# A change to a kernel

A Trainium2 kernel in raw Bass. Each change is traced through the code before it is run; then its result is given, and at the end why.

## The inputs

From the reference program:

~~~python
kernel_name = 'mk_decoder_preln_d2_seqx_r4_f2d535'
~~~

The reference program's inputs, by name, type and shape:

~~~text
x: float32 [8, 256, 256]
ctx_1024: float32 [8, 256, 256]
mask_SxS2_ik0: int32 [256, 256]
L0_attn_W_Q: float32 [256, 1024]
L0_attn_b_Q: float32 [1024]
L0_attn_W_K: float32 [256, 256]
L0_attn_b_K: float32 [256]
L0_attn_W_V: float32 [256, 256]
L0_attn_b_V: float32 [256]
L0_attn_sink_scalars: float32 [64]
L0_attn_v_nulls: float32 [4, 256]
L0_attn_W_O: float32 [4, 256, 256]
L0_attn_W_O_bias: float32 [4, 256]
L0_xattn_Wq: float32 [256, 256]
L0_xattn_bq: float32 [256]
L0_xattn_Wk: float32 [256, 256]
L0_xattn_bk: float32 [256]
L0_xattn_Wv: float32 [256, 256]
L0_xattn_bv: float32 [256]
L0_xattn_scale: float32 [1, 1, 256]
L0_ffn_Wq: float32 [16, 64, 256]
L0_ffn_Wk: float32 [16, 64, 256]
L0_ffn_Wv: float32 [8, 64, 256]
L0_ffn_Ws: float32 [16, 8, 256]
L0_ffn_Wd: float32 [16, 8, 256]
L0_ffn_Wo: float32 [8, 256, 64]
L1_attn_context: float32 [2, 512, 192]
L1_attn_Wq: float32 [256, 1024]
L1_attn_Wk: float32 [192, 1024]
L1_attn_Wv: float32 [192, 1024]
L1_attn_Wout: float32 [1024, 256]
L1_attn_bout: float32 [256]
L1_xattn_w_q: float32 [256, 1024]
L1_xattn_w_k: float32 [256, 1024]
L1_xattn_w_v: float32 [256, 1024]
L1_xattn_out_w: float32 [256, 1024]
L1_xattn_out_b: float32 [256]
L1_ffn_w_in: float32 [1024, 256]
L1_ffn_w_out: float32 [256, 512]
L1_ffn_w1: float32 [1024, 256]
L1_ffn_w2: float32 [8, 256, 512]
L1_ffn_wg: float32 [2, 256]
L1_ffn_we: float32 [8, 256]
L1_ffn_gb: float32 [2]
L1_ffn_eb: float32 [8]
~~~

## The kernel

This version passes the check below. Parts that the changes do not touch are left out, as marked.

~~~python
# ... lines 1 to 4 stand in the diff
from concourse import mybir
F32 = mybir.dt.float32
I32 = mybir.dt.int32
F32R = mybir.dt.float32r
ALU = mybir.AluOpType
ACT = mybir.ActivationFunctionType
AX = mybir.AxisListType
P = 128
B, T, D = 8, 256, 256
TILES = B * T // P
TT = T // P
CC = D // P
LN_EPS = 1e-5
class Scope:
# ... lines 19 to 22 left out
    def sb(self, name, shape, dtype=F32):
        return self.stack.enter_context(self.nc.sbuf_tensor(f"{self.prefix}_{name}", shape, dtype))
    def sem(self, name):
        handle = Scope.semaphores.enter_context(self.nc.semaphore(f"{self.prefix}_{name}"))
        Scope.of_stage.append(handle)
        return handle
    def sems(self, name, n):
        return [self.sem(f"{name}{i}") for i in range(n)]
class Steps:
    def __init__(self, eng, sem, base=0, per=None):
        self.eng, self.sem, self.base, self.per, self.n = eng, sem, base, per, 0
    def did(self, instruction):
        instruction.then_inc(self.sem, 1)
        self.n += 1
    def wait(self):
        self.eng.wait_ge(self.sem, self.base + self.n)
    def link(self, instruction):
        self.did(instruction)
        self.wait()
    def end(self):
        assert self.per is None or self.n == self.per, (self.n, self.per)
def alone(eng, sem, value, passed):
    eng.wait_ge(sem, value)
    eng.sem_inc(passed, 1)
# ... lines 47 to 50 left out
HERE, AHEAD, OLD = "new", "ahead", "old"
def wait(eng, sem, value):
    if not isinstance(value, int) or value > 0:
        eng.wait_ge(sem, value)
def wait_alone(eng, sem, value, passed):
    if not isinstance(value, int) or value > 0:
        alone(eng, sem, value, passed)
# ... lines 58 to 64 left out
def units(b, lag, new, old, count=16):
    for j in range(count):
        v = j - lag
        yield (v % count, b * count + v) if (new if v >= 0 else old) else None
# ... lines 69 to 74 left out
        self.runs = 0
        self.own, self.variance_ready, self.std_ready = s.sem("own"), s.sem("variance_ready"), s.sem("std_ready")
        self.normalised, self.transposed, self.copied = (s.sems(n, TT) for n in ("normalised", "transposed", "copied"))
def normalise(nc, norm, x_all, xnT_all, ident, psum, loads, loaded):
    with ExitStack() as stack:
# ... lines 80 to 99 left out
        def _(dve):
# ... lines 101 to 104 left out
            step.wait()
# ... lines 106 to 111 left out
            with dve.Fori(0, B) as b:
                for t in range(TT):
                    dve.wait_ge(transposed[t], b0 + b)
                    tile = b * TT + t
                    dve.tensor_scalar(xn[:, t, :], x_all[:, bass.ds(tile, 1), :], rstd[:, bass.ds(tile, 1)],
                                      shift[:, bass.ds(tile, 1)], ALU.mult, ALU.add).then_inc(normalised[t], 1)
# ... lines 118 to 127 left out
        def _(act):
            act.wait_ge(variance_ready, run + 1)
            act.activation(std[:], mean_var[:, :, 1], ACT.Sqrt, bias=eps[:, 0:1]).then_inc(std_ready, 1)
            with act.Fori(0, B) as b:
                for t in range(TT):
                    act.wait_ge(transposed[t], b0 + b + 1)
# ... lines 134 to 158 stand in the diff
        wq, wqs = s.sb("wq", [P, CC, BR * D]), s.sb("wqs", [P, CC, BR * D])
        wk, wks, wv = s.sb("wk", [P, CC, D]), s.sb("wks", [P, CC, D]), s.sb("wv", [P, CC, D])
        wo = s.sb("wo", [P, BR * CC, D])
        bq = s.sb("bq", [P, 2, 8])
        bk = s.sb("bk", [P, 2, CC])
# ... lines 164 to 170 stand in the diff
        bo = s.sb("bo", [P, BR, D])
        ln_quarter = s.sb("ln_quarter", [P, 1])
        xnT = s.sb("xnT", [P, CC, T])
        rot = [s.sb(f"rot{i}", [P, 2, T]) for i in range(2)]
# ... lines 175 to 190 stand in the diff
        projected, v_done, norm_done, turn_done, out_done = (
            s.sem(n) for n in ("projected", "v_done", "norm_done", "turn_done", "out_done"))
        rot_made, v_taken, norm_taken, turn_taken, out_taken = (
# ... lines 194 to 202 stand in the diff
        x_biased = s.sem("x_biased")
        consts, passed, own = s.sem("consts"), s.sem("passed"), s.sem("own_setup")
# ... lines 205 to 211 stand in the diff
        normalise(nc, norm, x_all, xnT_all, ident, psum, loads, loaded)
        block = stack.enter_context(nc.Block())
# ... lines 214 to 217 left out
                sp.dma_start(xnT[:], xnT_all[:, bass.ds(b, 1), :, :]).then_inc(v_x_here, 16)
# ... lines 219 to 242 stand in the diff
                    for sem, value in spare_free:
                        wait(pe, sem, value)
                    if kind in "qk":
                        g = 0 if when == AHEAD else 1
                        lo = i * P if kind == "k" else (2 * i + g) * P
                        for v, weights in enumerate((wk, wks) if kind == "k" else (wq, wqs)):
# ... lines 249 to 252 left out
                        spare_free = [(rot_made, rotations(b, kind, i, when) + 1)]
                    elif kind == "v":
# ... lines 255 to 260 left out
                        spare_free = [(v_taken, bb + 1)]
                    elif kind == "norm":
                        pe.wait_ge(ksq_ready, bb + 1)
                        for g in range(CC):
                            ins = pe.matmul(spare[:, g * T:(g + 1) * T], same_head[:], ksq[:, g, :], start=True, stop=True)
# ... lines 266 to 272 stand in the diff
                        ins.then_inc(regrouped, 1)
                        spare_free = [(regroup_taken, bb * REGROUPS + i + 1)]
                    elif kind == "turn":
# ... lines 276 to 282 left out
                        spare_free = [(turn_taken, bb * 4 + i + 1)]
                    else:
                        for t in range(TT):
                            for k in range(8):
# ... lines 287 to 313 stand in the diff
            act.preload_act_table_set("natural_log_exp_and_others")
            act.wait_ge(consts, 1)
            def body(b, new, ahead, old):
                exists = {HERE: new, AHEAD: ahead, OLD: old}
                def take_turned(kind, i, when):
                    if kind == "turn":
                        act.wait_ge(turn_done, (b - 1) * 4 + i + 1)
# ... lines 321 to 374 stand in the diff
                            alone(pool, rot_made, r + 1, passed)
# ... lines 376 to 382 stand in the diff
                                wait_alone(pool, knormed, b + 1, passed)
# ... lines 384 to 404 stand in the diff
                            heads = slice(4 * q4, 4 * q4 + 4)
                            alone(pool, regroup_taken, bb * REGROUPS + i + 1, passed)
                            wait_alone(pool, turn_done, bb * 4, passed)
                            by_t = ctx[:].rearrange("p (r t) h d -> p r t h d", t=TT)
                            c4 = ctxn[:].rearrange("p t (r h) d -> p t r h d", r=BR)
# ... lines 410 to 413 left out
                            alone(pool, null_added, n4 + 1, passed)
                            alone(pool, inverted, n4 + 1, passed)
                            for t in range(TT):
                                inv = total[:].rearrange("p (r t) h -> p r t h", t=TT)[:, :, t, heads]
# ... lines 418 to 424 stand in the diff
        @block.vector
        def _(dve):
            dve.wait_ge(loaded, 16 * len(loads))
# ... lines 428 to 434 stand in the diff
            step.did(dve.tensor_tensor(vnull[:], vnull[:], by_head.unsqueeze(3).to_broadcast([P, BR, NH, DH]), ALU.mult))
            step.link(dve.tensor_tensor(bo[:, 0:2, :], bo[:, 0:2, :], bo[:, 2:4, :], ALU.add))
            step.link(dve.tensor_tensor(bo[:, 0, :], bo[:, 0, :], bo[:, 1, :], ALU.add))
            dve.tensor_scalar(bo[:, 0, :], bo[:, 0, :], 1.0 / BR, None, ALU.mult).then_inc(consts, 1)
            dve.wait_ge(consts, 1)
            def take_from_spare(b, kind, i, when):
                bb = b + 1 if when == AHEAD else b
                if kind in "qk":
                    r = rotations(b, kind, i, when)
                    bias, col = (bk, i) if kind == "k" else (bq, 2 * i + (0 if when == AHEAD else 1))
                    ps = spare.rearrange("p (v t) -> p v t", v=2)
                    dve.wait_ge(projected, r + 1)
                    wait(dve, rotated, r - 1)
                    for v in range(2):
                        ins = dve.scalar_tensor_tensor(rot[i % 2][:, v, :], ps[:, v, :], bias[:, v, col:col + 1],
                                                       rope[:, v, :], ALU.add, ALU.mult)
# ... lines 451 to 457 stand in the diff
                    ins.then_inc(v_taken, 1)
                elif kind == "norm":
                    dve.wait_ge(norm_done, bb + 1)
                    dve.tensor_scalar(ksq[:].rearrange("p g t -> p (g t)"), spare, 1e-6, None, ALU.max).then_inc(norm_taken, 1)
                elif kind == "regroup":
                    bb = b if when == HERE else b - 1
                    q4 = i // 2
                    heads = slice(4 * q4, 4 * q4 + 4)
                    dve.wait_ge(regrouped, bb * REGROUPS + i + 1)
                    wait(dve, null_added, bb * 4)
                    dve.tensor_copy(ctx[:, 4 * (i % 2):4 * (i % 2) + 4, heads, :],
                                    spare.rearrange("p (a h d) -> p a h d", a=4, h=4)[:, :, :, 0:DH + 1])\
                       .then_inc(regroup_taken, 1)
                    if i % 2:
                        n4 = bb * 4 + q4
                        dve.wait_ge(regroup_taken, bb * REGROUPS + i + 1)
                        wait(dve, ctx_ready, bb * 4)
# ... lines 475 to 481 left out
                        dve.reciprocal(total[:, :, heads], total[:, :, heads]).then_inc(inverted, 1)
                elif kind == "out":
                    dve.wait_ge(out_done, b)
                    dve.wait_ge(x_biased, b)
# ... lines 486 to 533 stand in the diff
HEADS_IN_CHUNK = P // (D // XH)
def linear_attention(nc, norm, x_all, xnT_all, ident, psum, a):
    with ExitStack() as stack:
# ... lines 537 to 541 left out
        same_head = s.sb("same_head", [P, P])
        head_mask = s.sb("head_mask", [P, HEADS_IN_CHUNK])
# ... lines 544 to 546 left out
        v1 = s.sb("v1", [P, TT, CC, P + 1])
        KVW = P + HEADS_IN_CHUNK
        kv = s.sb("kv", [P, CC, KVW])
        qT = s.sb("qT", [P, CC, T])
# ... lines 551 to 558 left out
        q_turned, qT_ready, out_ready, out_taken = (s.sem(n) for n in ("q_turned", "qT_ready", "out_ready", "out_taken"))
# ... lines 560 to 574 left out
        def _(pe):
            pe.wait_ge(loaded, 16 * len(loads))
            with pe.Fori(0, B) as b:
                pe.wait_ge(x_here, b * 16 + 16)
                pe.wait_ge(ctx_here, b * 16 + 16)
                pe.wait_ge(out_taken, b)
# ... lines 581 to 605 left out
        def _(act):
# ... lines 607 to 612 left out
            with act.Fori(0, B) as b:
# ... lines 614 to 625 left out
                act.activation(qT[:], psum[:, 4, :].rearrange("p (c t) -> p c t", c=CC), ACT.Copy).then_inc(qT_ready, 1)
        @block.vector
        def _(dve):
# ... lines 629 to 631 left out
            dve.tensor_scalar(scale_e[:], inv_scale[:], CAP, None, ALU.min).then_inc(consts, 1)
# ... lines 633 to 635 left out
            with dve.Fori(0, B) as b:
# ... lines 637 to 640 left out
                bias = lambda v: v[:].unsqueeze(1).to_broadcast([P, TT, D])
# ... lines 642 to 707 left out
SH, SDH, SE = 16, 64, 8
SG = SH * SE
SPAIRS = SH // 2
# ... lines 711 to 728 left out
def last_in_banks(new, ahead, old):
    exists = {HERE: new, AHEAD: ahead, OLD: old}
    last = {}
    for p in range(SPAIRS):
        for kind, i, when, bank in SW_BEFORE.get(p, []) + SW_BETWEEN.get(p, []):
# ... lines 734 to 776 left out
        qT, kT = s.sb("qT", [P, SPAIRS, T]), s.sb("kT", [P, SPAIRS, T])
        WRING = 4
        weights, turned_w = s.sb("weights", [P, WRING, 2, TT, T]), s.sb("turned_w", [P, 2, 2, TT, T])
        negmax, sums = s.sb("negmax", [P, SPAIRS, 2, TT]), s.sb("sums", [P, SPAIRS, 2, TT])
# ... lines 781 to 788 left out
        scored, max_ready, exp_done, inverted, scaled, turned, turned_taken, summed, attn_taken = (
            s.sem(n) for n in ("scored", "max_ready", "exp_done", "inverted", "scaled", "turned", "turned_taken",
                               "summed", "attn_taken"))
        regathered, regather_taken, u_ready, uT_taken, out_ready, out_taken = (
            s.sem(n) for n in ("regathered", "regather_taken", "u_ready", "uT_taken", "out_ready", "out_taken"))
# ... lines 794 to 1102 left out
AH, AD = 8, 128
KEYS, CTX = 1024, 192
# ... lines 1105 to 1113 left out
        kT = [s.sb(f"kT_{part}", [P, AH, KEYS], F32R) for part in ("hi", "lo")]
        qT = [s.sb(f"qT_{part}", [P, AH, T], F32R) for part in ("hi", "lo")]
# ... lines 1116 to 1120 left out
        negmax, sums = s.sb("negmax", [P, U]), s.sb("sums", [P, U])
# ... lines 1122 to 1124 left out
        q_ready, q_high, q_taken, scored, max_ready, exp_done, turned = (
            s.sem(n) for n in ("q_ready", "q_high", "q_taken", "scored", "max_ready", "exp_done", "turned"))
        half_taken = s.sems("half_taken", 2)
        summed, head_taken, own = s.sem("summed"), s.sem("head_taken"), s.sem("own")
        o_turned, o_turned_taken, out_ready, out_taken = (
            s.sem(n) for n in ("o_turned", "o_turned_taken", "out_ready", "out_taken"))
# ... lines 1131 to 1291 left out
CH, CD = 16, 64
PAIRS = CH // 2
# ... lines 1294 to 1309 left out
        qT, kT = ([s.sb(f"{n}_{part}", [P, PAIRS, T], F32R) for part in ("hi", "lo")] for n in ("qT", "kT"))
# ... lines 1311 to 1314 left out
        rowmax, negmax, sums = (s.sb(n, [P, PAIRS, 2, TT]) for n in ("rowmax", "negmax", "sums"))
        oT = s.sb("oT", [P, PAIRS, T])
        loaded, ctx_here, own_setup, passed = (s.sem(n) for n in ("loaded", "ctx_here", "own_setup", "passed"))
        qk_ready, qk_high, qk_taken, v_ready, v_taken = (
            s.sem(n) for n in ("qk_ready", "qk_high", "qk_taken", "v_ready", "v_taken"))
        scored, maxed, max_ready, exp_done, inverted, scaled, turned, turned_taken, summed, oT_ready = (
            s.sem(n) for n in ("scored", "maxed", "max_ready", "exp_done", "inverted", "scaled", "turned",
                               "turned_taken", "summed", "oT_ready"))
        x_biased, out_ready, out_taken, pool_passed = (
            s.sem(n) for n in ("x_biased", "out_ready", "out_taken", "pool_passed"))
# ... lines 1325 to 1530 left out
def experts(nc, norm, x_all, xnT_all, ident, psum, a):
    with ExitStack() as stack:
# ... lines 1533 to 1541 left out
        pair = lambda name, shape: tuple(s.sb(f"{name}_{part}", [P] + shape, F32R) for part in ("hi", "lo"))
        hid_pairs = [pair("w_in", [CC, 2 * HID]), pair("w1", [CC, 2 * HID])]
        out_pairs = [pair("w_out", [KH, D]), pair("w2", [KH, NE * D])]
        half = lambda n: tuple(w[:, n * KH // 2:(n + 1) * KH // 2, :] for w in out_pairs[1])
# ... lines 1546 to 1558 left out
        loaded, x_here, projected, silu_done, hidden_taken = (
            s.sem(n) for n in ("loaded", "x_here", "projected", "silu_done", "hidden_taken"))
        gates_ready, shifted, exp_done, own = s.sem("gates_ready"), s.sem("shifted"), s.sem("exp_done"), s.sem("own")
# ... lines 1562 to 1580 left out
        def _(pe):
            pe.wait_ge(loaded, 16 * len(loads))
            with pe.Fori(0, B) as b:
# ... lines 1584 to 1607 left out
                for t in range(TT):
                    for r in range(NR):
# ... lines 1610 to 1616 left out
                        for k in range(KH):
                            cols = slice(0, D) if r == 0 else slice((r - 1) * 512, r * 512)
# ... lines 1619 to 1646 left out
        def _(dve):
# ... lines 1648 to 1651 left out
            with dve.Fori(0, B) as b:
# ... lines 1653 to 1681 left out
                dve.wait_ge(exp_done, b + 1)
# ... lines 1683 to 1698 left out
                for t in range(TT):
                    R0 = (b * TT + t) * NR
                    x_t = x_all[:, bass.ds(b * TT + t, 1), :].rearrange("p a d -> p (a d)")
                    for r in range(NR):
# ... lines 1703 to 1707 left out
                        for half in range(2):
                            e = 2 * (r - 1) + half
                            dve.wait_ge(routed_taken, R0 + r) if half == 0 else step.wait()
# ... lines 1711 to 1719 left out
def build(nc, inputs, out):
    with ExitStack() as stack:
# ... lines 1722 to 1725 left out
        ident = s.sb("ident", [P, P])
        psum = stack.enter_context(nc.psum_tensor("psum", [P, 8, 512], F32))
        x_loaded, stored = s.sem("x_loaded"), s.sem("stored")
        norm = Norm(Scope(nc, stack, "ln"))
        with nc.Block() as block:
            @block.sync
            def _(sp):
                sp.dma_start(ident[:], inputs["ident"]).then_inc(x_loaded, 16)
# ... lines 1734 to 1761 left out
    return np.ascontiguousarray(np.stack([cos, sin], axis=1))
def _blocks(width):
    i = np.arange(P) // width
    return (i[:, None] == i[None, :]).astype(np.float32)
def _layouts(n):
    half = DH // 2
    plain = np.concatenate([np.arange(0, DH, 2), np.arange(1, DH, 2)])
    swapped = np.roll(plain, half)
    cols = {v: (np.arange(BR * NH)[:, None] * DH + p[None, :]).ravel() for v, p in (("", plain), ("s", swapped))}
    out = {"ident": np.eye(P, dtype=np.float32), "x": n["x"]}
    W, bias = n["L0_attn_W_Q"], n["L0_attn_b_Q"]
    out["a0_wq"], out["a0_wqs"] = W[:, cols[""]], W[:, cols["s"]]
    out["a0_bq"] = np.stack([bias[cols[v]].reshape(8, P).T for v in ("", "s")], axis=1)
    W, bias = n["L0_attn_W_K"], n["L0_attn_b_K"]
    out["a0_wk"], out["a0_wks"] = W[:, cols[""][:D]], W[:, cols["s"][:D]]
    out["a0_bk"] = np.stack([bias[cols[v][:D]].reshape(CC, P).T for v in ("", "s")], axis=1)
    out["a0_wv"], out["a0_bv"] = n["L0_attn_W_V"], n["L0_attn_b_V"]
    out["a0_wo"] = n["L0_attn_W_O"].reshape(BR * D, D)
    out["a0_bo"] = n["L0_attn_W_O_bias"].reshape(-1)
    out["a0_vnull"] = n["L0_attn_v_nulls"].reshape(-1)
# ... lines 1782 to 1792 stand in the diff
    out["f0_wq"], out["f0_wk"] = n["L0_ffn_Wq"].reshape(-1, D).T, n["L0_ffn_Wk"].reshape(-1, D).T
    out["f0_wo"] = n["L0_ffn_Wo"].transpose(0, 2, 1).reshape(-1, D)
    out["f0_rev"] = np.arange(8, 0, -1, dtype=np.float32)
# ... lines 1796 to 1820 left out
~~~

## The check

Each version is built for the chip and then run in the instruction-level simulator with its race detector on. The run must end, and the outputs must be finite and agree with the reference within bounds. A version can fail by a data race, a semaphore race, a deadlock, NaN or inf, wrong values, a read of memory that it has not written, or a refusal by the build. The simulator fills memory that was never written with NaN and refuses most reads of bytes that still belong to an earlier tile.

## Change 1, to the kernel above

~~~diff
--- before.py
+++ after.py
@@ -1,4 +1,5 @@
 from contextlib import ExitStack
+import itertools
 import math
 import numpy as np
 import concourse.bass as bass
@@ -134,25 +135,30 @@
                     act.activation(xnT_all[:, bass.ds(b, 1), :, t * P:(t + 1) * P], psT[:, t, 0:CC, :],
                                    ACT.Copy).then_inc(copied[t], 1)
 BR, NH, DH = 4, 16, 16
-NU = NH
-RING = 8
-K1 = BR * T
-UNIT = BR * T + BR * P
+PAIRS_OF_HEADS, QUADS, SLOTS = NH // 2, NH // 4, 3
+PAIR_RING = 4
+COLS = T + P
+VCOLS = 32
 SILU_SCALE = math.pi / math.sqrt(3.0)
 CAP = 44.0
-SOFTPLUS_LAG, THRESHOLD_LAG, SUM_LAG = 1, 6, 8
-SILU_EVERY, SILU_FROM, SILU_TO = 4, 5, 2
-SPARE = {0: [("regroup", 2, OLD), ("regroup", 3, OLD)], 1: [("q", 0, HERE)], 2: [("q", 1, HERE)],
-         3: [("q", 2, HERE), ("q", 3, HERE)], 4: [("regroup", 4, OLD), ("regroup", 5, OLD)], 5: [("k", 0, AHEAD)],
-         6: [("k", 1, AHEAD)], 7: [("v", 0, HERE)], 8: [("regroup", 6, OLD), ("regroup", 7, OLD)],
-         9: [("norm", 0, AHEAD), ("q", 0, AHEAD)], 10: [("turn", 0, OLD), ("turn", 1, OLD)],
-         11: [("turn", 2, OLD), ("turn", 3, OLD)], 12: [("regroup", 0, HERE), ("regroup", 1, HERE)],
-         13: [("q", 1, AHEAD), ("q", 2, AHEAD)], 14: [("q", 3, AHEAD)], 15: [("out", 0, OLD)]}
+FUTURE = -1e30
+BESIDE_SLOT = {(0, 0): [("q", 0, HERE)], (0, 1): [("q", 1, HERE)], (0, 2): [("q", 2, HERE)],
+               (1, 0): [("q", 3, HERE)], (1, 1): [("regroup", 4, OLD), ("regroup", 5, OLD)], (1, 2): [("k", 0, AHEAD)],
+               (2, 0): [("k", 1, AHEAD)], (2, 1): [("v", 0, HERE)],
+               (3, 0): [("regroup", 6, OLD), ("regroup", 7, OLD)], (3, 1): [("norm", 0, AHEAD)], (3, 2): [("q", 0, AHEAD)],
+               (4, 0): [("q", 1, AHEAD)], (4, 1): [("q", 2, AHEAD)], (4, 2): [("q", 3, AHEAD)],
+               (5, 0): [("turn", 0, OLD)], (5, 1): [("turn", 1, OLD)], (5, 2): [("turn", 2, OLD)],
+               (6, 0): [("turn", 3, OLD)], (6, 1): [("out", 0, OLD)], (6, 2): [("regroup", 0, HERE), ("regroup", 1, HERE)],
+               (7, 0): [("regroup", 2, HERE), ("regroup", 3, HERE)]}
 REGROUPS = 8
 ROTATED = 2 + 2 * BR
 def rotations(b, kind, i, when):
     place = i if when == HERE else 4 + i if kind == "k" else 6 + i
     return b * ROTATED + 6 + place
+def quad_at(b, at, new, old):
+    if at >= 0:
+        return (at, b * QUADS + at) if new else None
+    return (QUADS + at, b * QUADS + at) if old else None
 def attention0(nc, norm, x_all, xnT_all, ident, psum, a):
     with ExitStack() as stack:
         s = Scope(nc, stack, "a0")
@@ -164,7 +170,8 @@
         bv = s.sb("bv", [P, D])
         rope = s.sb("rope", [P, 2, T])
         same_head = s.sb("same_head", [P, P])
-        head_mask = s.sb("head_mask", [P, 8])
+        parity = s.sb("parity", [P, 2])
+        future_f, future, ident_r = s.sb("future_f", [P, P]), s.sb("future", [P, P], F32R), s.sb("ident_r", [P, P], F32R)
         sinks = s.sb("sinks", [P, BR * NH])
         sinks_eps = s.sb("sinks_eps", [P, BR, NH])
         vnull = s.sb("vnull", [P, BR, NH, DH])
@@ -175,16 +182,16 @@
         qT = s.sb("qT", [P, CC, BR, T])
         kT = s.sb("kT", [P, CC, T])
         ksq = s.sb("ksq", [P, CC, T])
-        kT_head = s.sb("kT_head", [P, NH, T])
-        v1 = s.sb("v1", [P, TT, NH, DH + 1])
-        e = s.sb("e", [P, 2, UNIT])
-        w = s.sb("w", [P, RING, UNIT])
+        kT_half = s.sb("kT_half", [P, 2, CC, T])
+        v1 = s.sb("v1", [P, TT, NH, VCOLS])
+        e = s.sb("e", [P, SLOTS, 1024])
+        w = s.sb("w", [P, PAIR_RING, 2, 2, 2, COLS])
         sumT = s.sb("sumT", [P, 2, BR * T])
         ctx = s.sb("ctx", [P, BR * TT, NH, DH + 1])
         total = s.sb("total", [P, BR * TT, NH])
         ctxn = s.sb("ctxn", [P, TT, BR * NH, DH])
         ctxT = s.sb("ctxT", [P, TT, 8, P])
-        psS = [psum[:, 3 * i:3 * i + 3, :].rearrange("p k n -> p (k n)") for i in range(2)]
+        psS = [psum[:, 2 * x:2 * x + 2, :].rearrange("p k n -> p (k n)") for x in range(SLOTS)]
         psO = psum[:, 6, :]
         spare = psum[:, 7, :]
         loaded, v_x_here = s.sem("loaded"), s.sem("v_x_here")
@@ -194,9 +201,9 @@
             s.sem(n) for n in ("rot_made", "v_taken", "norm_taken", "turn_taken", "out_taken"))
         rotated, ksq_ready, ln_k, knorm_ready, knormed, kheads_ready = (
             s.sem(n) for n in ("rotated", "ksq_ready", "ln_k", "knorm_ready", "knormed", "kheads_ready"))
-        scored, exp_done, ln_done, softplus_done, masked, silu_done, weights_done, summed, sums_taken = (
-            s.sem(n) for n in ("scored", "exp_done", "ln_done", "softplus_done", "masked", "silu_done",
-                               "weights_done", "summed", "sums_taken"))
+        scored, exp_done, ln_done, capped, silu_done, weights_done, summed, sums_taken = (
+            s.sem(n) for n in ("scored", "exp_done", "ln_done", "capped", "silu_done", "weights_done", "summed",
+                               "sums_taken"))
         regrouped, regroup_taken = s.sem("regrouped"), s.sem("regroup_taken")
         totalled, inverted, null_added, ctx_ready = (
             s.sem(n) for n in ("totalled", "inverted", "null_added", "ctx_ready"))
@@ -205,7 +212,7 @@
         loads = [(wk[:], chunked(a["wk"])), (wks[:], chunked(a["wks"])), (wv[:], chunked(a["wv"])),
                  (wq[:], chunked(a["wq"])), (wqs[:], chunked(a["wqs"])), (wo[:], chunked(a["wo"])),
                  (bq[:], a["bq"]), (bk[:], a["bk"]), (bv[:], over_partitions(a["bv"], D)),
-                 (rope[:], a["rope"]), (same_head[:], a["same_head"]), (head_mask[:], a["head_mask"]),
+                 (rope[:], a["rope"]), (same_head[:], a["same_head"]), (parity[:], a["parity"]), (future_f[:], a["future"]),
                  (sinks[:], over_partitions(a["sinks"], BR * NH)),
                  (vnull[:].rearrange("p r h d -> p (r h d)"), over_partitions(a["vnull"], BR * D)),
                  (bo[:].rearrange("p r d -> p (r d)"), over_partitions(a["bo"], BR * D))]
@@ -219,24 +226,52 @@
         @block.tensor
         def _(pe):
             pe.wait_ge(loaded, 16 * len(loads))
-            def sum_half(b, unit, half):
-                u, n = unit
-                if u == 0 and half == 0:
+            def score_slot(bb, step, x):
+                n, g = bb * PAIRS_OF_HEADS + step, step // 4
+                if x == 0 and step % 4 == 0:
+                    pe.wait_ge(kheads_ready, bb * 2 + g + 1)
+                    pe.wait_ge(rotated, bb * ROTATED + 6 + 4 * g)
+                if not isinstance(n, int) or n > 0:
+                    pe.wait_ge(capped, (n - 1) * SLOTS + x + 1)
+                heads = [4 * (step // 2) + step % 2 + 2 * h for h in range(2)]
+                rows = [slice(32 * (u % 8 // 2), 32 * (u % 8 // 2) + 32) for u in heads]
+                if x < 2:
+                    for h in range(2):
+                        pe.matmul(psum[:, 2 * x + h, :], kT_half[rows[h], step % 2, g, 0:P], qT[rows[h], g, 2 * x:2 * x + 2, :],
+                                  start=True, stop=False)
+                    for h in range(2):
+                        ins = pe.matmul(psum[:, 2 * x + h, :].rearrange("p (r t) -> p r t", r=2)[:, :, 0:P], ident_r[:],
+                                        future[:].unsqueeze(1).to_broadcast([P, 2, P]), start=False, stop=True)
+                else:
+                    for h, half in ((0, 0), (1, 1), (1, 0), (0, 1)):
+                        pe.matmul(psum[:, 4 + half, h * T:(h + 1) * T], kT_half[rows[h], step % 2, g, P:T],
+                                  qT[rows[h], g, 2 * half:2 * half + 2, P:T], start=True, stop=False)
+                    for half in range(2):
+                        ins = pe.matmul(psum[:, 4 + half, :].rearrange("p (r t) -> p r t", r=4), ident_r[:],
+                                        future[:].unsqueeze(1).to_broadcast([P, 4, P]), start=False, stop=True)
+                ins.then_inc(scored, 1)
+            def sum_half(b, quad, half):
+                k, n = quad
+                if k == 0 and half == 0:
                     pe.wait_ge(v_taken, b + 1)
-                pe.wait_ge(weights_done, n + 1)
+                pe.wait_ge(weights_done, 2 * n + half + 1)
                 wait(pe, sums_taken, 2 * n + half)
-                pe.matmul(psO[0:DH + 1, :], v1[:, 0, u, :], w[:, u % RING, half * 512:(half + 1) * 512],
-                          start=True, stop=False)
-                lo = K1 + half * 256
-                pe.matmul(psO[0:DH + 1, :].rearrange("p (r t) -> p r t", r=2)[:, :, P:T], v1[:, 1, u, :],
-                          w[:, u % RING, lo:lo + 256].rearrange("p (r t) -> p r t", r=2), start=False, stop=True)\
-                  .then_inc(summed, 1)
+                for tile in range(TT):
+                    for h4 in range(4):
+                        branches = w[:, (2 * k + h4 % 2) % PAIR_RING, half, h4 // 2, :, :]
+                        out = psO[VCOLS * h4:VCOLS * h4 + VCOLS, :].rearrange("p (r t) -> p r t", r=2)
+                        cols, to = (slice(0, T), out) if tile == 0 else (slice(T, COLS), out[:, :, P:T])
+                        ins = pe.matmul(to, v1[:, tile, 4 * k + h4, :], branches[:, :, cols], start=(tile == 0),
+                                        stop=(tile == TT - 1))
+                ins.then_inc(summed, 1)
             def body(b, new, ahead, old):
                 exists = {HERE: new, AHEAD: ahead, OLD: old}
                 of = {HERE: b, AHEAD: b + 1, OLD: b - 1}
-                spare_free = [(out_taken, b - 1), (rot_made, b * ROTATED + (6 if new or ahead else 0))]
-                if old:
-                    spare_free.append((regroup_taken, (b - 1) * REGROUPS + 2))
+                spare_free = []
+                if new and not old:
+                    spare_free = [(rot_made, b * ROTATED + 6)]
+                elif old:
+                    spare_free = [(regroup_taken, (b - 1) * REGROUPS + 4)]
                 def pass_through_spare(kind, i, when):
                     nonlocal spare_free
                     bb = of[when]
@@ -266,7 +301,7 @@
                         ins.then_inc(norm_done, 1)
                         spare_free = [(norm_taken, bb + 1)]
                     elif kind == "regroup":
-                        pe.wait_ge(sums_taken, (bb * NU + i // 2 * 4 + 4) * 2)
+                        pe.wait_ge(sums_taken, (bb * QUADS + i // 2) * 2 + i % 2 + 1)
                         for k in range(4):
                             lo = i % 2 * 512 + k * P
                             ins = pe.transpose(spare[:, k * P:(k + 1) * P], sumT[:, i // 2 % 2, lo:lo + P], ident[:])
@@ -287,27 +322,18 @@
                                 ins = pe.matmul(spare[:, t * D:(t + 1) * D], ctxT[:, t, k, :], wo[:, k, :],
                                                 start=(k == 0), stop=(k == 7))
                         ins.then_inc(out_done, 1)
-                for j, summed_unit in enumerate(units(b, SUM_LAG, new, old)):
-                    beside = [item for item in SPARE[j] if exists[item[2]]]
-                    if summed_unit:
-                        sum_half(b, summed_unit, 0)
-                    for kind, i, when in beside[:-1][0:1]:
-                        pass_through_spare(kind, i, when)
-                    if new:
-                        g, n = j // 8, b * NU + j
-                        if j % 8 == 0:
-                            pe.wait_ge(kheads_ready, b * 2 + g + 1)
-                            pe.wait_ge(rotated, b * ROTATED + 6 + 4 * g)
-                        wait(pe, softplus_done, n - 1)
-                        for half in range(2):
-                            pe.matmul(psS[j % 2][:, half * 512:(half + 1) * 512], kT_head[:, j, 0:P],
-                                      qT[:, g, 2 * half:2 * half + 2, :], start=True, stop=True)
-                        pe.matmul(psS[j % 2][:, K1:UNIT], kT_head[:, j, P:T], qT[:, g, :, P:T],
-                                  start=True, stop=True).then_inc(scored, 1)
-                    if summed_unit:
-                        sum_half(b, summed_unit, 1)
-                    for kind, i, when in beside[1:] or beside:
-                        pass_through_spare(kind, i, when)
+                for step in range(PAIRS_OF_HEADS):
+                    quad = quad_at(b, (step - 3) // 2, new, old) if step % 2 else None
+                    for x in range(SLOTS):
+                        for kind, i, when in BESIDE_SLOT.get((step, x), []):
+                            if exists[when]:
+                                pass_through_spare(kind, i, when)
+                        if step < PAIRS_OF_HEADS - 1 and new:
+                            score_slot(b, step + 1, x)
+                        elif step == PAIRS_OF_HEADS - 1 and ahead:
+                            score_slot(b + 1, 0, x)
+                        if quad and x < 2:
+                            sum_half(b, quad, x)
             over_batches(pe, body)
         @block.scalar
         def _(act):
@@ -321,54 +347,52 @@
                         wait(act, out_done, b - 1)
                         act.activation(ctxT[:, i // 2, 4 * (i % 2):4 * (i % 2) + 4, :],
                                        spare.rearrange("p (k n) -> p k n", k=4), ACT.Copy).then_inc(turn_taken, 1)
-                for j in range(NU):
-                    n = b * NU + j
-                    beside = [item for item in SPARE[j] if exists[item[2]]]
-                    for kind, i, when in beside[:-1][0:1]:
-                        take_turned(kind, i, when)
-                    if new:
-                        act.wait_ge(scored, n + 1)
-                        act.activation(e[:, j % 2, :], psS[j % 2], ACT.Exp).then_inc(exp_done, 1)
-                        act.wait_ge(exp_done, n + 1)
-                        act.activation(e[:, j % 2, :], e[:, j % 2, :], ACT.Ln, bias=1.0).then_inc(ln_done, 1)
-                    for kind, i, when in beside[1:] or beside:
-                        take_turned(kind, i, when)
-                    if ahead and j == 9:
-                        act.wait_ge(norm_taken, b + 2)
-                        act.activation(ksq[:], ksq[:], ACT.Ln).then_inc(ln_k, 1)
-                        act.wait_ge(ln_k, b + 2)
-                        act.activation(ksq[:], ksq[:], ACT.Exp, scale=-0.5, bias=ln_quarter[:, 0:1]).then_inc(knorm_ready, 1)
-                    if j % SILU_EVERY == SILU_EVERY - 1:
-                        those = [v for v in range(j - SILU_FROM, j - SILU_TO + 1) if (new if v >= 0 else old)]
-                        if those:
-                            for v in those:
-                                wu = w[:, v % RING, :]
-                                act.wait_ge(masked, b * NU + v + 1)
-                                act.activation(wu, wu, ACT.Silu, scale=SILU_SCALE).then_inc(silu_done, 1)
+                for step in range(PAIRS_OF_HEADS):
+                    for x in range(SLOTS):
+                        n = (b * PAIRS_OF_HEADS + step) * SLOTS + x
+                        if new:
+                            act.wait_ge(scored, n + 1)
+                            act.activation(e[:, x, :], psS[x], ACT.Exp).then_inc(exp_done, 1)
+                            act.wait_ge(exp_done, n + 1)
+                            act.activation(e[:, x, :], e[:, x, :], ACT.Ln, bias=1.0).then_inc(ln_done, 1)
+                        for kind, i, when in BESIDE_SLOT.get((step, x), []):
+                            if exists[when]:
+                                take_turned(kind, i, when)
+                        if ahead and (step, x) == (3, 2):
+                            act.wait_ge(norm_taken, b + 2)
+                            act.activation(ksq[:], ksq[:], ACT.Ln).then_inc(ln_k, 1)
+                            act.wait_ge(ln_k, b + 2)
+                            act.activation(ksq[:], ksq[:], ACT.Exp, scale=-0.5, bias=ln_quarter[:, 0:1]).then_inc(knorm_ready, 1)
+                        quad = quad_at(b, step // 2 - 1, new, old) if (step % 2, x) == (0, 0) else None
+                        if quad:
+                            k, n = quad
+                            act.wait_ge(capped, (n * 2 + 2) * SLOTS)
+                            for half in range(2):
+                                for pair in range(2):
+                                    wu = w[:, (2 * k + pair) % PAIR_RING, half].rearrange("p h r t -> p (h r t)")
+                                    act.activation(wu, wu, ACT.Silu, scale=SILU_SCALE).then_inc(silu_done, 1)
                             act.preload_act_table_set("natural_log_exp_and_others")
             over_batches(act, body)
         @block.gpsimd
         def _(pool):
             pool.wait_ge(consts, 1)
-            def head_rows(g, first, last):
-                for u in range(8 * g + first, 8 * g + last):
-                    ins = pool.tensor_scalar(kT_head[:, u, :], kT[:, g, :], head_mask[:, u % 8:u % 8 + 1], 1.0,
+            def head_rows(g):
+                for odd in range(2):
+                    ins = pool.tensor_scalar(kT_half[:, odd, g, :], kT[:, g, :], parity[:, odd:odd + 1], 1.0,
                                              ALU.mult, ALU.mult)
-                    if u % 8 == 7:
-                        ins.then_inc(kheads_ready, 1)
+                ins.then_inc(kheads_ready, 1)
             def body(b, new, ahead, old):
-                softplus_units = list(units(b, SOFTPLUS_LAG, new, old))
-                for j in range(NU):
-                    if softplus_units[j]:
-                        u, n = softplus_units[j]
-                        alone(pool, softplus_done, n + 1, passed)
-                        for part in (w[:, u % RING, 0:K1].rearrange("p (r t) -> p r t", r=BR)[:, :, 0:P],
-                                     w[:, u % RING, K1:UNIT].rearrange("p (r t) -> p r t", r=BR)):
-                            ins = pool.affine_select(out=part, in_=part, compare_op=ALU.is_ge, fill=0.0, base=0,
-                                                     pattern=[[0, BR], [1, P]], channel_multiplier=-1)
-                        ins.then_inc(masked, 1)
-                    for kind, i, when in SPARE[j]:
-                        if kind in "qk" and (new if when == HERE else ahead):
+                exists = {HERE: new, AHEAD: ahead, OLD: old}
+                per_batch = PAIRS_OF_HEADS * SLOTS
+                for step, x in itertools.product(range(PAIRS_OF_HEADS), range(SLOTS)):
+                    if new and (step, x) == (0, 0):
+                        wait_alone(pool, scored, b * per_batch, passed)
+                        alone(pool, knormed, b + 1, passed)
+                        head_rows(1)
+                    for kind, i, when in BESIDE_SLOT.get((step, x), []):
+                        if not exists[when]:
+                            continue
+                        if kind in "qk":
                             g = 0 if when == AHEAD else 1
                             r = rotations(b, kind, i, when)
                             out = kT[:, i, :] if kind == "k" else qT[:, g, i, :]
@@ -376,7 +400,7 @@
                             if kind == "k":
                                 wait_alone(pool, kheads_ready, b * 2 + 2, passed)
                             else:
-                                wait_alone(pool, scored, b * NU + (8 if when == AHEAD else 0), passed)
+                                wait_alone(pool, scored, (b * 2 + (1 if when == AHEAD else 0)) * per_batch // 2, passed)
                             pool.tensor_tensor(out, rot[i % 2][:, 0, :], rot[i % 2][:, 1, :], ALU.add).then_inc(rotated, 1)
                             if kind == "k":
                                 alone(pool, rotated, r + 1, passed)
@@ -384,21 +408,7 @@
                                 ins = pool.tensor_tensor(ksq[:, i, :], out, out, ALU.mult)
                                 if i == 1:
                                     ins.then_inc(ksq_ready, 1)
-                    if new and j < 4:
-                        if j == 0:
-                            wait_alone(pool, scored, b * NU, passed)
-                            alone(pool, knormed, b + 1, passed)
-                        head_rows(1, 2 * j, 2 * j + 2)
-                    if ahead and j == 10:
-                        alone(pool, knorm_ready, b + 2, passed)
-                        pool.tensor_tensor(kT[:], kT[:], ksq[:], ALU.mult).then_inc(knormed, 1)
-                    if ahead and 11 <= j < 15:
-                        if j == 11:
-                            wait_alone(pool, scored, b * NU + 8, passed)
-                            alone(pool, knormed, b + 2, passed)
-                        head_rows(0, 2 * (j - 11), 2 * (j - 11) + 2)
-                    for kind, i, when in SPARE[j]:
-                        if kind == "regroup" and i % 2 and (new if when == HERE else old):
+                        if kind == "regroup" and i % 2:
                             bb = b if when == HERE else b - 1
                             q4 = i // 2
                             n4 = bb * 4 + q4
@@ -418,7 +428,13 @@
                                 ins = pool.tensor_tensor(c4[:, t, :, heads, :], c4[:, t, :, heads, :],
                                                          inv.unsqueeze(3).to_broadcast([P, BR, 4, DH]), ALU.mult)
                             ins.then_inc(ctx_ready, 1)
-                    if old and j == 12:
+                    if ahead and (step, x) == (3, 2):
+                        alone(pool, knorm_ready, b + 2, passed)
+                        pool.tensor_tensor(kT[:], kT[:], ksq[:], ALU.mult).then_inc(knormed, 1)
+                        wait_alone(pool, scored, (b * 2 + 1) * per_batch // 2, passed)
+                        alone(pool, knormed, b + 2, passed)
+                        head_rows(0)
+                    if old and (step, x) == (5, 0):
                         x_b = x_all[:, bass.ds((b - 1) * TT, TT), :]
                         pool.tensor_tensor(x_b, x_b, bo[:, 0:1, :].to_broadcast([P, TT, D]), ALU.add).then_inc(x_biased, 1)
             over_batches(pool, body)
@@ -428,7 +444,9 @@
             step = Steps(dve, own)
             step.did(dve.memset(ln_quarter[:], math.log(0.25)))
             step.did(dve.memset(v1[:, :, :, DH:DH + 1], 1.0))
-            step.did(dve.memset(sumT[:], 0.0))
+            step.did(dve.memset(v1[:, :, :, DH + 1:VCOLS], 0.0))
+            step.did(dve.tensor_copy(future[:], future_f[:]))
+            step.did(dve.tensor_copy(ident_r[:], ident[:]))
             step.link(dve.tensor_scalar(sinks[:], sinks[:], SILU_SCALE, None, ALU.mult))
             by_head = sinks[:].rearrange("p (r h) -> p r h", r=BR)
             step.did(dve.tensor_scalar(sinks_eps[:], by_head, 1e-6 * SILU_SCALE, None, ALU.add))
@@ -451,7 +469,7 @@
                     ins.then_inc(rot_made, 1)
                 elif kind == "v":
                     dve.wait_ge(v_done, bb + 1)
-                    wait(dve, summed, b * NU * 2)
+                    wait(dve, summed, b * QUADS * 2)
                     for t in range(TT):
                         ins = dve.tensor_tensor(v1[:, t, :, 0:DH], spare[:, t * D:(t + 1) * D].rearrange("p (h d) -> p h d", d=DH),
                                                 bv[:].rearrange("p (h d) -> p h d", d=DH), ALU.add)
@@ -486,48 +504,50 @@
                     x_b = x_all[:, bass.ds((b - 1) * TT, TT), :]
                     dve.scalar_tensor_tensor(x_b, spare.rearrange("p (t d) -> p t d", t=TT), 1.0 / BR, x_b,
                                              ALU.mult, ALU.add).then_inc(out_taken, 1)
+            def take_sums(quad, half):
+                k, n = quad
+                dve.wait_ge(summed, 2 * n + half + 1)
+                if half == 0:
+                    wait(dve, regrouped, (n - 1) * 2)
+                dve.tensor_copy(sumT[:, k % 2, half * 512:(half + 1) * 512], psO).then_inc(sums_taken, 1)
+            def threshold(quad):
+                k, n = quad
+                for half in range(2):
+                    for pair in range(2):
+                        dve.wait_ge(silu_done, n * 4 + half * 2 + pair + 1)
+                        for h in range(2):
+                            for r in range(2):
+                                part = w[:, (2 * k + pair) % PAIR_RING, half, h, r, :]
+                                col = (2 * half + r) * NH + 4 * k + pair + 2 * h
+                                ins = dve.scalar_tensor_tensor(part, part, sinks[:, col:col + 1], part, ALU.is_ge, ALU.mult)
+                    ins.then_inc(weights_done, 1)
             def body(b, new, ahead, old):
                 exists = {HERE: new, AHEAD: ahead, OLD: old}
-                below_sink, summed_units = list(units(b, THRESHOLD_LAG, new, old)), list(units(b, SUM_LAG, new, old))
-                def take_sums(unit, half):
-                    u, n = unit
-                    dve.wait_ge(summed, 2 * n + half + 1)
-                    if u % 4 == 0 and half == 0:
-                        bb = b if u < NU - SUM_LAG else b - 1
-                        wait(dve, regrouped, bb * REGROUPS + 2 * (u // 4) - 2)
-                    lo = 32 * (u % 4)
-                    dve.tensor_copy(sumT[lo:lo + DH + 1, u // 4 % 2, half * 512:(half + 1) * 512], psO[0:DH + 1, :])\
-                       .then_inc(sums_taken, 1)
-                def threshold(unit, branches):
-                    u, n = unit
-                    dve.wait_ge(silu_done, n + 1)
-                    for r in branches:
-                        for part in (w[:, u % RING, r * T:(r + 1) * T], w[:, u % RING, K1 + r * P:K1 + (r + 1) * P]):
-                            ins = dve.scalar_tensor_tensor(part, part, sinks[:, r * NH + u:r * NH + u + 1], part,
-                                                           ALU.is_ge, ALU.mult)
-                    if BR - 1 in branches:
-                        ins.then_inc(weights_done, 1)
-                softplus_units = list(units(b, SOFTPLUS_LAG, new, old))
-                for j in range(NU):
-                    beside = [item for item in SPARE[j] if exists[item[2]]]
-                    if summed_units[j]:
-                        take_sums(summed_units[j], 0)
-                    for kind, i, when in beside[:-1][0:1]:
-                        take_from_spare(b, kind, i, when)
-                    if softplus_units[j]:
-                        u, n = softplus_units[j]
-                        dve.wait_ge(ln_done, n + 1)
-                        wait(dve, summed, (n - RING + 1) * 2)
-                        dve.scalar_tensor_tensor(w[:, u % RING, :], e[:, u % 2, :], CAP, psS[u % 2],
-                                                 ALU.min, ALU.max).then_inc(softplus_done, 1)
-                    if below_sink[j]:
-                        threshold(below_sink[j], (0, 1))
-                    if summed_units[j]:
-                        take_sums(summed_units[j], 1)
-                    if below_sink[j]:
-                        threshold(below_sink[j], (2, 3))
-                    for kind, i, when in beside[1:] or beside:
-                        take_from_spare(b, kind, i, when)
+                for step in range(PAIRS_OF_HEADS):
+                    summed_quad = quad_at(b, (step - 3) // 2, new, old) if step % 2 else None
+                    silu_quad = quad_at(b, step // 2 - 1, new, old) if step % 2 == 0 else None
+                    for x in range(SLOTS):
+                        n = (b * PAIRS_OF_HEADS + step) * SLOTS + x
+                        if new:
+                            if x == 0 and step % 2 == 0:
+                                wait(dve, summed, (b * QUADS + step // 2 - 1) * 2)
+                            dve.wait_ge(ln_done, n + 1)
+                            wu = w[:, step % PAIR_RING]
+                            if x < 2:
+                                out = wu[:, x, :, :, 0:T].rearrange("p h r t -> p (h r) t")
+                            else:
+                                out = wu[:, :, :, :, T:COLS].rearrange("p a h r t -> p (a h r) t")
+                            count = 4 if x < 2 else 8
+                            by_count = lambda z: z.rearrange("p (n t) -> p n t", n=count)
+                            dve.scalar_tensor_tensor(out, by_count(e[:, x, :]), CAP, by_count(psS[x]), ALU.min, ALU.max)\
+                               .then_inc(capped, 1)
+                        for kind, i, when in BESIDE_SLOT.get((step, x), []):
+                            if exists[when]:
+                                take_from_spare(b, kind, i, when)
+                        if summed_quad and x < 2:
+                            take_sums(summed_quad, x)
+                        if silu_quad and x == 0:
+                            threshold(silu_quad)
             over_batches(dve, body)
 FOCUS_EPS = 1e-6
 XH = 16
@@ -1782,11 +1802,12 @@
     out["a0_sinks"] = n["L0_attn_sink_scalars"]
     out["a0_rope"] = _rope_tables()
     out["a0_same_head"] = _blocks(DH)
-    out["a0_head_mask"] = np.ascontiguousarray(_blocks(DH)[:, ::DH])
+    out["a0_parity"] = (np.arange(P)[:, None] // DH % 2 == np.arange(2)[None, :]).astype(np.float32)
+    out["a0_future"] = np.where(np.arange(P)[:, None] > np.arange(P)[None, :], FUTURE, 0.0).astype(np.float32)
     for name in ("q", "k", "v"):
         out[f"x0_w{name}"], out[f"x0_b{name}"] = n[f"L0_xattn_W{name}"], n[f"L0_xattn_b{name}"]
     out["x0_scale"] = n["L0_xattn_scale"].reshape(-1)
-    out["x0_same_head"], out["x0_head_mask"] = out["a0_same_head"], out["a0_head_mask"]
+    out["x0_same_head"], out["x0_head_mask"] = out["a0_same_head"], np.ascontiguousarray(_blocks(DH)[:, ::DH])
     out["x0_ctxT"] = n["ctx_1024"].transpose(0, 2, 1).reshape(B * D, T)
     out["f0_wg"] = np.concatenate([n["L0_ffn_Ws"].reshape(-1, D), n["L0_ffn_Wd"].reshape(-1, D)]).T
     out["f0_wv"] = n["L0_ffn_Wv"].reshape(-1, D).T
~~~

### Trace

1. Hunks in order.
- Import: `itertools`.
- Constants: units of one head become pairs and quads, with `SLOTS = 3`. `SPARE` becomes `BESIDE_SLOT`, and `quad_at` replaces `units` here.
- Buffers: `head_mask` becomes `parity`; `future_f`, `future` and `ident_r` (F32R) are added. `kT_head` becomes `kT_half`, `v1` is padded to 32 columns, and `e` and `w` are reshaped. `psS` is now three slots on banks 0-1, 2-3 and 4-5; `psO` stays bank 6 and `spare` bank 7.
- Semaphores: `capped` replaces `softplus_done` and `masked`.
- PE: `score_slot`, a new `sum_half`, a new starting `spare_free`, and a new loop.
- ACT, Pool, DVE: loops by step and slot; the causal mask moves from Pool to a PE addition.
- Host: `a0_parity`, `a0_future`, and `x0_head_mask` computed directly.

2. Space. `e` goes from 2·1536·4 = 12288 bytes to 3·1024·4 = 12288. `w` goes from 8·1536·4 = 49152 to 4·8·384·4 = 49152. `kT_head` at 16384 becomes `kT_half` at 4096. `v1` goes from 2176 to 4096, and the 128-column tables add 1536. The total falls.

3. Who fills the new operands? `parity` and `future_f` are in `loads`. `future` and `ident_r` are copied by DVE before `consts`. PE itself waits only for `loaded`, but the first `score_slot` waits for `kheads_ready`, which Pool raises after `pool.wait_ge(consts, 1)`. Columns 17 to 31 of `v1` are set to 0.0, and column 16 to 1.0. All are written before use.

4. Scoring trips. The body with only `ahead` (b = -1) scores step 0 of batch 0 at step 7. It needs `rotated >= 6`; the AHEAD rotations have r = 0 to 5, so six increments exist. Step 4 needs 10, from HERE r = 6 to 9 at (0,0) through (1,0), and it is scored during step 3. Step s waits `capped` of step s-1 in the same slot. These counts are reachable.

5. `w` ring of four pairs. At step 2 DVE waits `summed >= (4b)*2`, which is the last quad of b-1. PE sums that quad at step 1, since (1-3)//2 = -1. It was thresholded at step 0. At step 4 quad 0 must be summed, and PE does that at step 3. Does the ACT in-place Silu run too early? `capped >= (2n+2)*3` covers both pairs of the quad. No overwrite and no cycle appear.

6. `sum_half`: four outputs of 32 rows at partitions 0, 32, 64 and 96 of bank 6, each with its own `start` at tile 0. The Trainium skill's PSUM page gives the zero region as bank by written quadrant, so each head clears only its own quadrant. All 128 rows of `psO` are written, so the whole-bank copy into `sumT` is defined. Reuse of `sumT` waits `regrouped >= (n-1)*2`, which covers quad n-2.

7. Slots 0 and 1 of `score_slot`: each bank gets one `start=True` matmul over 512 columns, then an addition over the first 128 queries of each branch. The bits are set there, so the mask is added. Exp(-1e30) = 0, Ln(1) = 0, and max(0, -1e30) = 0. The values are right.

8. Slot 2: does each `start=True` leave the neighbour alone? Bank 4 receives (h=0) in columns 0-255, then (h=1) in columns 256-511, both with `start=True, stop=False`. The second clears the bits of the entire bank across the quadrants, including columns 0-255. Then the `ident_r`/`future` matmul with `start=False` covers all 512 columns. Columns 0-255 have clear bits and are overwritten by 0 or -1e30, so the scores of head h=0 are lost. In bank 5 the order is (1,1), then (0,1), so head h=1 is lost. Every slot 2 therefore carries constants in half of its columns: a finite fault.

9. The `spare` chain, bank 7. `pass_through_spare` waits what is in `spare_free`, and each kind then replaces it. A normal body (new, ahead and old) ends on `regroup` 3 HERE, and the next starts with `(regroup_taken, (b - 1) * REGROUPS + 4)`: 4 is right. The body without `old` starts with `rot_made >= b*10+6`, also right.

10. What follows `out`? Its branch ends with `ins.then_inc(out_done, 1)` and the printed lines go directly on to the step loop; it never sets `spare_free`. Before, `out` was last, at j = 15, and the next body opened with `[(out_taken, b - 1), ...]`. That entry is removed. Now `out` is at (6,1), followed by `("regroup", 0, HERE)` at (6,2).

11. Trace for b = 1, step 6. `turn` 3 leaves `spare_free = [(turn_taken, 4)]`, as bb = 0. `out` waits for it, writes bank 7 and raises `out_done` to 1. PE then runs `score_slot(1, 7, 1)`, which waits for `capped` of step 6, slot 1. At (6,2) regroup 0 finds the stale `(turn_taken, 4)`, already met, and waits `sums_taken >= (1*4+0)*2+0+1` = 9. Then it transposes into `spare`.

12. Does any of these waits imply that DVE has read `out`? DVE at step 6, slot 1 first issues the `capped` instruction, then `take_from_spare` for `out`: `out_done >= 1`, `x_biased >= 1`, and the `scalar_tensor_tensor` that reads `spare` and raises `out_taken`. The `capped` increment is therefore earlier than the read. `sums_taken` 9 is quad 4, half 0, which DVE takes at step 3, earlier still. Step 6 is even, so PE has no `sum_half` there. Nothing orders the DVE read of bank 7 before the PE transpose into it.

13. Could a left-out line close it? The start of `out` is printed whole, and regroup's lines stand in the diff. `over_batches` is left out, but it lies outside the body and cannot put a wait between two items of one. With B = 8, bodies that have both `old` and `new` must occur.

14. Pool and ACT, briefly. Pool's `head_rows(0)` waits `scored` of (2b+1)*12, the end of group 0's slots. Its q additions wait the matching half batches. `ksq` passes through `norm_taken`, `ln_k` and `knorm_ready`, as before. No blocked cycle shows up.

15. Weighing. Two faults stand: the unordered reuse of bank 7 after `out`, and the lost slot 2 scores. The race is met in the first body holding both `out` and a following regroup, while the run is still going, and no schedule adds the missing edge. The forecast is a data race on the `spare` bank.

Verdict before the run: it fails with a data race (chance of passing: 4 in 100).

### Result

The version failed with a data race.

~~~text
PsumBankConflict: PSUM bank conflict (core 0): PE WRITE(psum) and the earlier PE WRITE(psum) both use PSUM bank 4, partitions 0-31, and nothing orders them: the earlier instruction is PE instruction #67 and engine PE is only synchronized with PE instructions through #58. PSUM collision: two Tensor Engine matmuls from different row tiles (stationary operands at SBUF partitions 0 and 32, tiling mode 32x128) write the same PSUM bank quadrant (partitions 0-127 and 0-127) without ordering. The PE array runs different row tiles of one tiling mode concurrently; on trn2 this is NRT error 1004 (PSUM_COLLISION) at 4 or more fp32 columns per matmul and silently wrong sums at 1-2 columns.
Prior Instruction I-293 :  PE Matmult out=[dt.float32@psum_set+2048:[[4096, 128], [1, 256]]] in=[dt.float32@a0_qT_set+128:[[2048, 32], [256, 2], [1, 128]], dt.float32@a0_kT_half_set+128:[[1024, 32], [1, 128]]] start_tensor_calc=True stop_tensor_calc=False tile_size=(32, 128) tile_position=(0, 0) 
Current Instruction I-295 :  PE Matmult out=[dt.float32@psum_set+2304:[[4096, 128], [1, 256]]] in=[dt.float32@a0_qT_set+65664:[[2048, 32], [256, 2], [1, 128]], dt.float32@a0_kT_half_set+32896:[[1024, 32], [1, 128]]] start_tensor_calc=True stop_tensor_calc=False tile_size=(32, 128) tile_position=(32, 0) 
~~~

## Trying a fix

The message names two score matmuls of slot 2 in `score_slot`. I-293 has its stationary operand at partition 0 and writes the first 256 columns of bank 4; I-295 has its own at partition 32 and writes the other 256. These are heads h=0 and h=1 under `psum[:, 4 + half, h * T:(h + 1) * T]`, which the change introduced. PE waits only through #58, so #67 may overlap the earlier write. Step 8 found the lost scores in these lines, but not this collision. A repair must keep row tiles out of each other's bank. One bank per head, as in slots 0 and 1, also leaves one `start=True` per bank; a wait between the heads would leave the cleared bits. DVE must follow the new order. Steps 10 to 12 name another unordered reuse, bank 7 after `out`, mended too.

~~~diff
--- before.py
+++ after.py
@@ -244,7 +244,7 @@
                                         future[:].unsqueeze(1).to_broadcast([P, 2, P]), start=False, stop=True)
                 else:
-                    for h, half in ((0, 0), (1, 1), (1, 0), (0, 1)):
-                        pe.matmul(psum[:, 4 + half, h * T:(h + 1) * T], kT_half[rows[h], step % 2, g, P:T],
-                                  qT[rows[h], g, 2 * half:2 * half + 2, P:T], start=True, stop=False)
+                    for h in range(2):
+                        pe.matmul(psum[:, 4 + h, :], kT_half[rows[h], step % 2, g, P:T], qT[rows[h], g, :, P:T],
+                                  start=True, stop=False)
                     for half in range(2):
                         ins = pe.matmul(psum[:, 4 + half, :].rearrange("p (r t) -> p r t", r=4), ident_r[:],
@@ -323,4 +323,5 @@
                                                 start=(k == 0), stop=(k == 7))
                         ins.then_inc(out_done, 1)
+                        spare_free = [(out_taken, bb + 1)]
                 for step in range(PAIRS_OF_HEADS):
                     quad = quad_at(b, (step - 3) // 2, new, old) if step % 2 else None
@@ -535,11 +536,14 @@
                             wu = w[:, step % PAIR_RING]
                             if x < 2:
-                                out = wu[:, x, :, :, 0:T].rearrange("p h r t -> p (h r) t")
+                                outs = [wu[:, x, :, :, 0:T].rearrange("p h r t -> p (h r) t")]
                             else:
-                                out = wu[:, :, :, :, T:COLS].rearrange("p a h r t -> p (a h r) t")
-                            count = 4 if x < 2 else 8
+                                outs = [wu[:, half, h, :, T:COLS] for h in range(2) for half in range(2)]
+                            count, size = (4, 1024) if x < 2 else (2, 256)
                             by_count = lambda z: z.rearrange("p (n t) -> p n t", n=count)
-                            dve.scalar_tensor_tensor(out, by_count(e[:, x, :]), CAP, by_count(psS[x]), ALU.min, ALU.max)\
-                               .then_inc(capped, 1)
+                            for place, out in enumerate(outs):
+                                lo = place * size
+                                ins = dve.scalar_tensor_tensor(out, by_count(e[:, x, lo:lo + size]), CAP,
+                                                               by_count(psS[x][:, lo:lo + size]), ALU.min, ALU.max)
+                            ins.then_inc(capped, 1)
                         for kind, i, when in BESIDE_SLOT.get((step, x), []):
                             if exists[when]:
~~~

Banks 4 and 5 each receive one row tile and one `start=True` over 512 columns, so the mask adds to live scores. DVE reads 256 columns at a time in head, half order, and `capped` still rises once per slot, on the last of four instructions. `out_taken` reaches `bb + 1` at (6,1), before regroup 0 on both engines, so no cycle arises. Space is unchanged. A fault behind the left-out lines, or F32R masking beside fp32 scores, remains the main doubt. Chance of passing: 77 in 100.

The patched version passed the check.

The run confirms that the three hunks together pass; it was not run on a chip, and no run tested the hunk for bank 7 alone. The patch cures the collision by placement and adds only the `out_taken` wait that bank 7 lacked. It gives up one DVE instruction for slot 2, now four. The forecast's "on the last of four instructions" holds only there: slots 0 and 1 still issue one. The try's "#67 may overlap the earlier write" is wrong: by the message #67 is the earlier write, I-293, and the later I-295 may overlap it. Its "must keep row tiles out of each other's bank" is stricter than the rule, which lets row tiles share a bank when their writes are ordered.

## Why change 1 failed

Different row tiles of one tiling mode may not write one PSUM bank quadrant at the same time, and software has to order them; the message says so, and the Trainium skill's PSUM page states the same rule. Before the change nothing could break it here: the scores took `kT_head[:, j, 0:P]`, a masked operand over all 128 partitions. The slices `kT_half[rows[h], ...]` of 32 partitions made row tiles of them.

The hazard exists on a chip too: the skill page measures error 1004 at four or more fp32 columns, and these write 256.

The trace in hindsight. The outcome was reached by a wrong cause: steps 10 to 13 decided it with the bank 7 reuse after `out`, while the message names two PE writes to bank 4. Step 8 looked at those very matmuls but tested only the cleared bits, never the row tiles. Step 15 is false: "Two faults stand" omits the row tile collision, a third, and the race it ranks first, met "in the first body holding both `out` and a following regroup" (b = 1), comes after it; slot 2 is first scored in the b = -1 body. Step 9 is false for that body, which has no `old` and starts with an empty `spare_free`. Its "each kind then replaces it" is false too: `out` does not, as step 10 found.

The failing run reached neither of the two faults that the trace named. The lost scores of step 8 agree with the zero region rule, and the patched version's one `start=True` per bank removes them.

To carry over. When a change packs several TensorE matmuls into one PSUM bank, check the start partitions of their stationary operands as well as their columns and `start` flags: different row tiles of one tiling mode writing one bank quadrant need an ordering between them, or a bank or a quadrant each.
